# A change to a kernel

A Trainium2 kernel in raw Bass. Each change is traced through the code before it is run; then its result is given, and at the end why.

## The kernel

This version passes the check below. Parts that the changes do not touch are left out, as marked.

~~~python
from contextlib import ExitStack, contextmanager
import numpy as np
import concourse.bass as bass
from concourse import mybir
F32 = mybir.dt.float32
BF16 = mybir.dt.bfloat16
I32 = mybir.dt.int32
U32 = mybir.dt.uint32
ALU = mybir.AluOpType
ACT = mybir.ActivationFunctionType
AX = mybir.AxisListType
P = 128
SEQ = 64
LN_EPS = 1e-5
RSQRT_BITS = float(0x5F3759DF)
# ... lines 16 to 22 left out
UNROLL = 4
GROUP = 4
PEEL = 8
class Kept:
    def __init__(self, tiles):
        self.tiles = tiles
@contextmanager
def stage_semaphores(nc):
    made = []
    def new(name):
        made.append(nc.alloc_semaphore(name))
        return made[-1]
    yield new
    numbers = sorted(s.num for s in made)
    while numbers:
        n = next((n for n in range(1, len(numbers)) if numbers[n] != numbers[0] + n), len(numbers))
        nc.gpsimd.sem_clear(range(numbers[0], numbers[0] + n))
        numbers = numbers[n:]
    for s in made:
        nc.release_semaphore(s)
def pipeline(eng, tiles, step, lag, unroll=UNROLL, peel=PEEL):
    body = (tiles - peel) // unroll
    for i in range(peel):
        step(i, i % unroll)
    with eng.Fori(0, body) as j:
        for u in range(unroll):
            step(j * unroll + (peel + u), u)
    for i in range(peel + body * unroll, tiles + lag):
        step(i, i % unroll)
def late(t, n):
    return not isinstance(t, int) or t >= n
def has(t, tiles):
    return not isinstance(t, int) or 0 <= t < tiles
def bc(ap, axis, n):
    return ap.unsqueeze(axis).to_broadcast([*ap.shape[:axis], n, *ap.shape[axis:]])
def keep_with_stats(dve, row, kept, st, mv, kept_mv, t, st_ready, mv_ready, mv_kept):
    dve.bn_stats(st, row).then_inc(st_ready, 1)
    dve.wait_ge(st_ready, t + 1)
    dve.tensor_scalar(kept, row, 1.0, None, ALU.mult)
    dve.bn_aggr(mv, st).then_inc(mv_ready, 1)
    dve.wait_ge(mv_ready, t + 1)
    dve.tensor_scalar(kept_mv, mv, 1.0, None, ALU.mult).then_inc(mv_kept, 1)
def group_pipeline(eng, tiles, step, lag):
    pipeline(eng, tiles // GROUP, step, lag, 2, 6)
def group(g):
    return bass.ds(g * GROUP, GROUP)
class LoadedStats:
    def __init__(self, dve, k, st, sems, first, count, fetch):
        self.dve, self.k, self.st, self.first, self.count, self.fetch = dve, k, st, first, count, fetch
        self.sums_ready, self.mv_ready, self.newton = sems
    def sums(self, n):
        dve, k = self.dve, self.k
        self.fetch(self.first + n)
        if n >= 2:
            dve.wait_ge(self.mv_ready, n - 1)
        for m in range(GROUP):
            op = dve.bn_stats(self.st[:, n % 2, m], k.x_res[:, (self.first + n) * GROUP + m])
        op.then_inc(self.sums_ready, 1)
    def aggregate(self, n):
        dve, k = self.dve, self.k
        dve.wait_ge(self.sums_ready, n + 1)
# ... lines 84 to 101 stand in the diff
        op = dve.tensor_scalar(to[:, n], k.x_res[:, t], k.ln_scale[:, bass.ds(t, 1)], k.ln_shift[:, bass.ds(t, 1)],
                               ALU.mult, ALU.add)
    return op
class GroupStats:
    def __init__(self, dve, tiles, row, all_stats, st, mv, st_ready, mv_ready, mv_kept):
        self.dve, self.groups, self.row, self.all_stats, self.st, self.mv = dve, tiles // GROUP, row, all_stats, st, mv
        self.st_ready, self.mv_ready, self.mv_kept = st_ready, mv_ready, mv_kept
    def by_row(self, g, v):
        for n in range(GROUP):
            op = self.dve.bn_stats(self.st[:, v, n], self.row[:, v, n])
        op.then_inc(self.st_ready, 1)
    def keep_and_aggregate(self, made, v):
        kept = made - 1
        if has(made, self.groups):
            self.dve.wait_ge(self.st_ready, made + 1)
            if late(made, 2):
                self.dve.wait_ge(self.mv_kept, made - 1)
        if has(kept, self.groups):
            self.dve.wait_ge(self.mv_ready, kept + 1)
            self.dve.tensor_scalar(self.all_stats[:, group(kept)], self.mv[:, 1 - v], 1.0, None, ALU.mult)\
                .then_inc(self.mv_kept, 1)
        if has(made, self.groups):
# ... lines 124 to 144 stand in the diff
    count = [0]
    def op(instruction):
        count[0] += 1
        instruction.then_inc(done, 1)
        dve.wait_ge(done, count[0])
    op(dve.tensor_tensor(part[:, 0], halves[:, :, 1], halves[:, :, 4], ALU.subtract))
    op(dve.tensor_tensor(part[:, 1], halves[:, :, 1], halves[:, :, 4], ALU.add))
    op(dve.tensor_tensor(part[:, 2], halves[:, :, 2], halves[:, :, 5], ALU.add))
    op(dve.scalar_tensor_tensor(out=part[:, 3], in0=part[:, 0], scalar=0.25, in1=part[:, 0], op0=ALU.mult, op1=ALU.mult))
    op(dve.scalar_tensor_tensor(out=mean_var[:, :, 1], in0=part[:, 2], scalar=1.0 / P, in1=part[:, 3],
                                op0=ALU.mult, op1=ALU.add))
    op(dve.tensor_scalar(mean_var[:, :, 0], part[:, 1], 0.5, None, ALU.mult))
    layer_norm_scales(dve, k, mean_var, scale, shift, newton)
def small_head_attention(nc, k, name, cross):
    NT = k.tiles
    SLOTS = 8
    scale = float(1.0 / np.sqrt(D0))
    wq, wk, wv, bq, bk, bv = ((k.x_wq, k.x_wk, k.x_wv, k.x_bq, k.x_bk, k.x_bv_rows) if cross else
                              (k.a_wq, k.a_wk, k.a_wv, k.a_bq, k.a_bk, k.a_bv))
    with ExitStack() as c:
        def sb(n, shape, dt=F32):
            return c.enter_context(nc.sbuf_tensor(f"{name}_{n}", shape, dt))
        def ps(n, shape):
            return c.enter_context(nc.psum_tensor(f"{name}_{n}", shape, F32))
        new_sem = c.enter_context(stage_semaphores(nc))
        def sem(n):
            return new_sem(f"{name}_{n}")
        xn = sb("xn", [P, 2, P])
        xt = sb("xt", [P, 2, P])
        k_sb = sb("k", [P, 2, P])
        q_sb = sb("q", [P, 2, P])
        decay_all = None if cross else sb("decay_all", [P, GRP, SEQ])
        km = sb("km", [P, 2, GRP, P])
        vbd = sb("vbd", [P, SLOTS, 2, PAIRS, 2, D0 + 1])
# ... lines 179 to 183 left out
        ctx_t = sb("ctx_t", [P, 4, P]) if cross else None
# ... lines 185 to 189 left out
        zero_rows = None if cross else sb("zero_rows", [P, ZEROED, P])
# ... lines 191 to 200 left out
        newton, from_halves = sem("newton"), sem("from_halves")
# ... lines 202 to 216 left out
        LAST = 8
# ... lines 218 to 220 left out
        def _(sp):
            if not cross:
# ... lines 223 to 235 left out
            pipeline(sp, NT, load_ctx, 0)
        if cross:
# ... lines 238 to 240 left out
        def _(pool):
            if cross:
                pool.memset(mean_rows[:], 1.0 / P).then_inc(folds_begun, 1)
            pool.memset(vbd[:], 0.0).then_inc(setup, 1)
            if not cross:
# ... lines 246 to 260 left out
            def add_bias(t, v):
                if cross:
# ... lines 263 to 269 left out
            def step(i, u):
                for stage, behind in ((split_heads, 3), (add_bias, 8), (subtract_max, 4)):
                    if has(i - behind, NT):
                        stage(i - behind, (u - behind) % SLOTS)
            pipeline(pool, NT, step, LAST, SLOTS, 2 * SLOTS)
        @block.tensor
        def _(pe):
            if cross:
# ... lines 278 to 289 left out
            def project(t, v):
# ... lines 291 to 296 left out
                if cross:
                    pe.wait_ge(ctx_loaded[v % 4], 16 + 4 * (t - v % 4))
                kv = ctx_t[:, v % 4] if cross else xt[:, v % 2]
# ... lines 300 to 350 left out
            def step(i, u):
                for stage, behind in ((scores, 4), (project, 2), (o_transpose, 8), (x_transpose, 1), (p_transpose, 6),
                                      (out_project, 8), (values, 7)):
                    if cross and stage in (o_transpose, out_project):
                        continue
                    if has(i - behind, NT):
                        stage(i - behind, (u - behind) % SLOTS)
            pipeline(pe, NT, step, LAST, SLOTS, 2 * SLOTS)
        @block.scalar
        def _(act):
            act.wait_ge(setup, 2)
            def normalise(t, v):
                if late(t, 2):
                    act.wait_ge(xt_made, t - 1)
                act.activation(xn[:, v % 2], k.x_res[:, t], ACT.Identity, scale=k.ln_scale[:, bass.ds(t, 1)],
                               bias=k.ln_shift[:, bass.ds(t, 1)]).then_inc(xn_ready, 1)
            def x_copy(t, v):
                act.wait_ge(xt_made, t + 1)
                if late(t, 2):
                    act.wait_ge(kv_made, t - 1)
                act.copy(xt[:, v % 2], xt_ps).then_inc(xt_ready, 1)
            def kv_copy(t, v):
                act.wait_ge(kv_made, t + 1)
                if late(t, 2):
                    act.wait_ge(km_ready, t - 1)
                act.activation(k_sb[:, v % 2], ps_kv[:, 0], ACT.Identity, bias=bk[:]).then_inc(k_ready, 1)
                if late(t, SLOTS):
                    act.wait_ge(o_made, t - SLOTS + 1)
                act.copy(vbd[:, v, :, :, :, 0:D0], ps_kv[:, 1:3].rearrange("p b (n h d) -> p b n h d", h=2, d=D0))\
                   .then_inc(v_ready, 1)
            def exponential(t, v):
                act.wait_ge(sub_ready, t + 1)
                act.activation(sd[:, v % 4], sd[:, v % 4], ACT.Exp, scale=scale).then_inc(p_ready, 1)
            def p_copy(t, v):
                act.wait_ge(pt_made, t + 1)
                if late(t, 2):
                    act.wait_ge(o_made, t - 1)
                act.copy(pt[:, v % 2], pt_ps).then_inc(pt_ready, 1)
            def o_copy(t, v):
                act.wait_ge(ot_made, t + 1)
                if has(t + 7, NT):
                    act.wait_ge(xt_made, t + 8)
                if late(t, 2):
                    act.wait_ge(y_made, t - 1)
                act.activation(ot_sb[:, v % 2], ot_ps, ACT.Identity, bias=bv[:]).then_inc(ot_ready, 1)
            def step(i, u):
                for stage, behind in ((exponential, 5), (o_copy, 8), (x_copy, 1), (kv_copy, 2), (p_copy, 6),
                                      (normalise, 0)):
                    if cross and stage is o_copy:
# ... lines 400 to 406 stand in the diff
        def _(dve):
            norm = ((k.o_mean_var, k.o_scale[:], k.o_shift[:]) if cross else
                    (k.mean_var, k.ln_scale[:], k.ln_shift[:]))
            if cross:
                dve.tensor_scalar(gain[:], k.x_wo[:], k.x_ln_g[:], None, ALU.mult).then_inc(gained, 1)
                dve.tensor_copy(shift_rows[:], k.x_ln_b[:].to_broadcast([P, P])).then_inc(gained, 1)
                dve.wait_ge(means_made, 1)
                dve.tensor_tensor(k.x_wo_centred[:], gain[:], ps_y[:, 0:P], ALU.subtract).then_inc(centred, 1)
                dve.tensor_tensor(k.x_bo_all[:], k.x_bo[:], ps_y[:, P:2 * P], ALU.add).then_inc(centred, 1)
                dve.tensor_tensor(k.f0_rw_centred[:], k.f0_rw[:], ps_y[:, 2 * P:2 * P + NE], ALU.subtract)\
                   .then_inc(centred, 1)
            def softmax(t, v):
                dve.wait_ge(s_made, t + 1)
                if late(t, 4):
                    dve.wait_ge(pt_made, t - 3)
                if cross:
                    for g in range(H0 // GRP):
                        masked = dve.scalar_tensor_tensor(out=sd[:, v % 4, GRP * g:GRP * (g + 1)],
                                                          in0=bc(k.mask_all[:, t], 1, GRP), scalar=NEG,
                                                          in1=s_ps[:, g].rearrange("p (h s) -> p h s", s=SEQ),
                                                          op0=ALU.mult, op1=ALU.add)
                        if g == 1:
                            masked.then_inc(half_taken, 1)
                    masked.then_inc(s_taken, 1)
                else:
                    by_group = sd[:, v % 4].rearrange("p (g h) s -> p g (h s)", h=GRP)
                    decays = bc(decay_all[:].rearrange("p h s -> p (h s)"), 1, 2)
                    dve.tensor_tensor(by_group[:, 0:2], s_ps[:, 0:2], decays, ALU.mult).then_inc(half_taken, 1)
                    dve.tensor_tensor(by_group[:, 2:4], s_ps[:, 2:4], decays, ALU.mult).then_inc(s_taken, 1)
                dve.wait_ge(s_taken, t + 1)
                dve.tensor_reduce(mx[:, v % 4], sd[:, v % 4], AX.X, ALU.max).then_inc(mx_ready, 1)
            def q_copy(t, v):
                dve.wait_ge(q_made, t + 1)
                if late(t, 2):
                    dve.wait_ge(s_made, t - 1)
                dve.tensor_scalar(q_sb[:, v % 2], ps_q[:, 0:P], bq[:], None, ALU.add).then_inc(q_ready, 1)
            def divide(t, v):
                dve.wait_ge(o_made, t + 1)
                dve.reciprocal(rec[:, v % 2], o_ps[:, :, D0]).then_inc(rec_ready, 1)
                if late(t, 2):
                    dve.wait_ge(o_kept if cross else ot_made, t - 1)
                dve.wait_ge(rec_ready, t + 1)
                dve.tensor_tensor(o_sb[:, v % 2], o_ps[:, :, 0:D0], rec[:, v % 2].unsqueeze(2).to_broadcast([P, H0, D0]),
                                  ALU.mult).then_inc(o_ready, 1)
            def residual(t, v):
                if cross:
                    dve.wait_ge(o_kept, t + 1)
                else:
                    dve.wait_ge(xb_ready, t + 1)
                    dve.wait_ge(y_made, t + 1)
                    dve.tensor_tensor(k.x_res[:, t], y_ps, xb[:, v % 2], ALU.add).then_inc(x_added, 1)
            def sums(t, v):
                if not cross:
                    dve.wait_ge(x_added, t + 1)
                dve.bn_stats(halves[:, t], (k.o_all if cross else k.x_res)[:, t]).then_inc(summed, 1)
            def make_mask(t, v):
                if not late(t, 4):
                    dve.wait_ge(mask_loaded, 16)
                dve.scalar_tensor_tensor(out=k.mask_all[:, bass.ds(t - 3, 4)], in0=k.mask_in[:, bass.ds(t - 3, 4)],
                                         scalar=0.0, in1=bc(k.future[:], 1, 4), op0=ALU.is_equal, op1=ALU.max)
            if not cross:
                dve.tensor_scalar(decay_all[:], bc(k.decay[:], 1, GRP), 1.0, None, ALU.mult).then_inc(decay_ready, 1)
                dve.wait_ge(decay_ready, 1)
            rest = LoadedStats(dve, k, rest_st, (rest_sums, rest_ready, rest_newton), NT // GROUP // 2, NT // GROUP // 2,
                               lambda g: dve.wait_ge(k.x_loaded[g], 16))
            def step(i, u):
                for stage, behind in ((softmax, 4), (residual, 8), (sums, 8), (q_copy, 2), (divide, 7)):
                    if has(i - behind, NT):
# ... lines 475 to 481 stand in the diff
            scales_from_halves(dve, k, halves[:], *norm, from_halves, newton)
def project_and_score(nc, k):
    NT = k.tiles
    NG = NT // GROUP
    with ExitStack() as c:
        def sb(n, shape, dt=F32):
            return c.enter_context(nc.sbuf_tensor(f"xp_{n}", shape, dt))
        def banks(n):
            return [c.enter_context(nc.psum_tensor(f"xp_{n}{u}", [P, GROUP, P], F32)) for u in range(2)]
        new_sem = c.enter_context(stage_semaphores(nc))
        def sem(n):
            return new_sem(f"xp_{n}")
        ROWS = [P, 2, GROUP, P]
        ot, xb, xt = sb("ot", ROWS), sb("xb", ROWS), sb("xt", ROWS)
        halves = sb("halves", [P, NT, 6])
        ps_t, ps_y, ps_x, ps_l = banks("t"), banks("y"), banks("x"), banks("l")
        l_ps = [ps_l[u][:].rearrange("p n c -> p (n c)")[:, 0:GROUP * NE] for u in range(2)]
        ot_made, ot_ready, y_made = sem("ot_made"), sem("ot_ready"), sem("y_made")
        xb_ready, x_added, summed = sem("xb_ready"), sem("x_added"), sem("summed")
        xt_made, xt_ready, l_made, l_kept = sem("xt_made"), sem("xt_ready"), sem("l_made"), sem("l_kept")
        newton, from_halves, scored = sem("newton"), sem("from_halves"), sem("scored")
        block = c.enter_context(nc.Block())
        def rows(g):
            return slice(g * GROUP, (g + 1) * GROUP)
        @block.gpsimd
        def _(pool):
            for g in range(NG):
                if g >= 2:
                    pool.wait_ge(x_added, g - 1)
                pool.tensor_tensor(xb[:, g % 2], k.x_res[:, rows(g)], bc(k.x_bo_all[:], 1, GROUP), ALU.add)\
                    .then_inc(xb_ready, 1)
        @block.tensor
        def _(pe):
# ... lines 515 to 574 left out
        def _(dve):
# ... lines 576 to 592 left out
            scales_from_halves(dve, k, halves[:], k.mean_var, k.ln_scale[:], k.ln_shift[:], from_halves, newton)
            dve.wait_ge(l_kept, NG)
            finish_scores(dve, k, k.f0_rb, scored)
def finish_scores(dve, k, bias, scored):
    E = [P, k.tiles, NE]
    dve.tensor_tensor(k.logits[:], k.logits[:], k.ln_scale[:].unsqueeze(2).to_broadcast(E), ALU.mult).then_inc(scored, 1)
    dve.wait_ge(scored, 1)
    dve.tensor_tensor(k.logits[:], k.logits[:], bc(bias[:], 1, k.tiles), ALU.add).then_inc(scored, 1)
def set_up(nc, k):
    NT = k.tiles
    with ExitStack() as c:
        new_sem = c.enter_context(stage_semaphores(nc))
        def sem(n):
            return new_sem(f"su_{n}")
        dist = c.enter_context(nc.sbuf_tensor("su_dist", [P, SEQ], F32))
        dd = c.enter_context(nc.sbuf_tensor("su_dd", [P, 1], F32))
        dd_neg = c.enter_context(nc.sbuf_tensor("su_dd_neg", [P, 1], F32))
        dd_abs = c.enter_context(nc.sbuf_tensor("su_dd_abs", [P, 1], F32))
        st = c.enter_context(nc.sbuf_tensor("su_st", [P, 2, GROUP, 6], F32))
        loaded, dd_loaded = sem("loaded"), sem("dd_loaded")
        newton = sem("newton")
        dd_ready, dec, st_ready, mv_ready = sem("dd_ready"), sem("dec"), sem("st_ready"), sem("mv_ready")
        block = c.enter_context(nc.Block())
        @block.sync
        def _(sp):
            for n in range(NT // GROUP):
                sp.dma_start(k.x_res[:, n * GROUP:(n + 1) * GROUP],
                             k.in_x[n * GROUP:(n + 1) * GROUP].rearrange("n p c -> p n c")).then_inc(k.x_loaded[n], 16)
        @block.scalar
        def _(act):
            act.dma_start(dist[:], k.in_dist).then_inc(dd_loaded, 16)
            act.dma_start(dd[:], k.in_dd.to_broadcast([P, 1])).then_inc(dd_loaded, 16)
            for tile, src in k.first_loads:
                act.dma_start(tile, src).then_inc(loaded, 16)
            act.wait_ge(dd_ready, 2)
            act.activation(k.decay[:], dist[:], ACT.Exp, scale=dd_abs[:]).then_inc(dec, 1)
            act.wait_ge(loaded, 16 * len(k.first_loads))
        @block.vector
        def _(dve):
            dve.wait_ge(dd_loaded, 32)
            dve.tensor_scalar(dd_neg[:], dd[:], -1.0, None, ALU.mult).then_inc(dd_ready, 1)
            dve.wait_ge(dd_ready, 1)
# ... lines 635 to 641 stand in the diff
    NS = slots
    with ExitStack() as c:
        def sb(n, shape, dt=F32):
            return c.enter_context(nc.sbuf_tensor(f"{name}_{n}", shape, dt))
        new_sem = c.enter_context(stage_semaphores(nc))
        def sem(n):
            return new_sem(f"{name}_{n}")
        E = [P, NT, NE]
        m = sb("m", [P, top, NT])
        key = sb("key", E)
        first = sb("first", [P, NT])
        oh = [sb(f"oh{n}", E) for n in range(top)]
        rest = sb("rest", E)
        sel_bf = sb("sel_bf", E, BF16)
        total = sb("total", E)
        rank = sb("rank", E)
        slot_e = sb("slot_e", E)
        keep = sb("keep", E)
        tmp = sb("tmp", E)
        slot = sb("slot", [P, top, NT])
        slot_i = sb("slot_i", [P, top, NT], I32)
        part_i = sb("part_i", [P, 2, top, NT], I32)
        part = sb("part", [P, 2, top, NT], BF16)
        zeros = sb("zeros", [P, NT])
        small = sb("small", [P, 6, NE])
        small_i = sb("small_i", [P, 2, NE], I32)
        lists = 2
        index = sb("index", [P, P, NT], BF16)
        tile_number = sb("tile_number", [P, NT, NS], BF16) if top == 1 else None
        row_hot = [sb(f"row_hot{n}", [P, P, NT], BF16) for n in range(top)]
        tile_hot = sb("tile_hot", [P, NT, NS], BF16)
        listed = [sb(f"listed{n}", [P, NT, lists, NS], BF16) for n in range(top)]
        w = sb("w", [P, 3, NT])
        id_i = sb("id_i", [P, NS], I32)
# ... lines 676 to 696 left out
        def _(pool):
            if xn is not None:
                for g in range(half_groups):
                    if g >= RING:
                        pool.wait_ge(pool_stored[g % RING], 16 * (g // RING))
                    for n in range(GROUP):
                        t = g * GROUP + n
                        op = pool.tensor_scalar(xn[:, 0, g % RING, n], k.x_res[:, t], k.ln_scale[:, t:t + 1],
                                                k.ln_shift[:, t:t + 1], ALU.mult, ALU.add)
# ... lines 706 to 723 left out
        def _(act):
            if xn is not None:
                for g in range(half_groups):
                    if g >= RING:
                        act.wait_ge(act_stored[g % RING], 16 * (g // RING))
                    for n in range(GROUP):
                        t = (half_groups + g) * GROUP + n
                        op = act.activation(xn[:, 1, g % RING, n], k.x_res[:, t], ACT.Identity,
                                            scale=k.ln_scale[:, t:t + 1], bias=k.ln_shift[:, t:t + 1])
# ... lines 733 to 751 left out
        def _(dve):
            count = [0]
            def op(instruction):
                count[0] += 1
                instruction.then_inc(done, 1)
                dve.wait_ge(done, count[0])
# ... lines 758 to 760 left out
            for n in range(top):
# ... lines 762 to 765 left out
                op(dve.tensor_reduce(first[:], key[:], AX.X, ALU.min))
                op(dve.tensor_tensor(oh[n][:], key[:], all_e(first[:]), ALU.is_equal))
                if n == 0 and top == 2:
                    op(dve.scalar_tensor_tensor(out=rest[:], in0=oh[0][:], scalar=-3e38, in1=scores[:],
                                                op0=ALU.mult, op1=ALU.add))
                    scores = rest
# ... lines 772 to 805 left out
            op(dve.tensor_copy(part[:], part_i[:]))
            dve.wait_ge(index_loaded, 16 if top == 2 else 32)
            for n in range(top):
                for half, of in enumerate(HALVES):
                    op(dve.tensor_tensor(row_hot[n][:, :, of], index[:, :, of], bc(part[:, 1, n, of], 1, P), ALU.is_equal))
                    shape = [P, NT // 2, NS]
                    op(dve.tensor_tensor(tile_hot[:, of], bc(k.iota_s[:, 0:NS], 1, NT // 2),
                                         part[:, 0, n, of].unsqueeze(2).to_broadcast(shape), ALU.is_equal))
# ... lines 814 to 827 left out
            op(dve.tensor_scalar(k.gather_idx[:, 0:NS].bitcast(I32), id_i[:], NT * P - 1, None, ALU.bitwise_and))
# ... lines 829 to 831 left out
def two_expert_ffn(nc, k):
    NT = k.tiles
    with ExitStack() as c:
# ... lines 835 to 853 left out
        newton, added_up = sem("newton"), sem("added_up")
        st_ready, mv_ready = sem("st_ready"), sem("mv_ready")
# ... lines 856 to 919 left out
                    e = i - 1
                    act.wait_ge(h_made, e + 1)
                    if e >= 2:
                        act.wait_ge(hid_ready, e - 1)
                    act.activation(gate[:, e % 2], ps_h[e % 2][:, 1], ACT.Silu).then_inc(gate_ready, 1)
                if i >= 2:
                    e = i - 2
                    act.wait_ge(y_made, e + 1)
                    act.copy(y[:, HALVES * e:HALVES * (e + 1)].rearrange("p n c -> p (n c)"), ps_y[:, 0:CAP])\
                       .then_inc(y_ready, 1)
        @block.sync
        def _(sp):
            for e in range(NE):
                sp.wait_ge(added[e], 16 * HALVES)
            for g in range(k.choice_bufs):
                load_choices(sp, k, g)
        @block.vector
        def _(dve):
            for e in range(NE):
                dve.wait_ge(gate_ready, e + 1)
                if e >= 2:
                    dve.wait_ge(y_made, e - 1)
                dve.tensor_tensor(hid[:, e % 2], ps_h[e % 2][:, 0], gate[:, e % 2], ALU.mult).then_inc(hid_ready, 1)
            def add_choices(g):
                dve.wait_ge(k.choice_loaded[g], 32)
                for n in range(2):
                    if n:
                        dve.wait_ge(added_up, 1)
                    for m in range(GROUP):
                        t = g * GROUP + m
                        op = dve.scalar_tensor_tensor(out=k.x_res[:, t], in0=k.choice[:, g, n, m],
                                                      scalar=k.w_token[:, n, t:t + 1], in1=k.x_res[:, t],
                                                      op0=ALU.mult, op1=ALU.add)
# ... lines 953 to 959 stand in the diff
        tiles = slice(n * k.tiles + g * GROUP, n * k.tiles + (g + 1) * GROUP)
        sp.dma_start(k.choice[:, g % k.choice_bufs, n], k.choice_dram[tiles].rearrange("n p c -> p n c"))\
          .then_inc(k.choice_loaded[g % k.choice_bufs], 16)
def wide_head_attention(nc, k):
    NT = k.tiles
    QUADS = H1 // 4
    ROWS = D1 // 2
    scale = float(D1) ** -0.5
    with ExitStack() as c:
        def sb(n, shape, dt=F32):
            return c.enter_context(nc.sbuf_tensor(f"wa_{n}", shape, dt))
        def ps(n, shape):
            return c.enter_context(nc.psum_tensor(f"wa_{n}", shape, F32))
        new_sem = c.enter_context(stage_semaphores(nc))
        def sem(n):
            return new_sem(f"wa_{n}")
        xn = sb("xn", [P, 2, P])
        xt = sb("xt", [P, 2, P])
        rot = [sb(f"rot{n}", [P, 2, 2, QUADS, P]) for n in range(2)]
        cross = [sb(f"cross{n}", [P, 2, QUADS, P]) for n in range(2)]
        later_keys = sb("later_keys", [P, QUADS, SEQ])
        v_sb = sb("v", [P, 2, 2, PAIRS, D1])
        sd = sb("sd", [P, 2, H1, SEQ])
        mx = sb("mx", [P, 2, H1])
        total = sb("total", [P, 2, H1])
        rec = sb("rec", [P, 2, H1])
        pt = sb("pt", [P, 2, PAIRS, P])
        ot = sb("ot", [P, 2, PAIRS, P])
        xb = sb("xb", [P, 2, P])
        own_prod = sb("own_prod", [P, 2, P])
        halves = sb("halves", [P, NT, 6])
        rest_st = sb("rest_st", [P, 2, GROUP, 6])
        ps_qk = ps("ps_qk", [P, 2, 512])
# ... lines 993 to 997 left out
        newton, from_halves = sem("newton"), sem("from_halves")
        near_sems, mid_sems, far_sems = ([sem(f"{part}_{n}") for n in ("sums", "ready", "newton")]
                                         for part in ("near", "mid", "far"))
# ... lines 1001 to 1015 left out
        LAST = 4
        NG, NEAR, MID = NT // GROUP, 3, 6
        def weighed_in(i):
            return {0: [1], 1: [2, 3]}.get(i, [NEAR + i // 2] if i % 2 == 0 and NEAR + i // 2 < NG else [])
        def summed_in(i):
            return [NEAR + i // 2 - 1] if i % 2 == 0 and 4 <= i < 2 * (NG - NEAR) + 2 else []
# ... lines 1022 to 1030 left out
        def _(pool):
            def rotate(n):
                def stage(t, v):
                    pool.wait_ge(crossed[n], t + 1)
                    pool.tensor_tensor(rot[n][:, v % 2], rot[n][:, v % 2], cross[n][:], ALU.add)\
# ... lines 1036 to 1059 left out
            def step(i, u):
                for stage, behind in ((rotate(1), 2), (divide, 3), (add_bias, 4), (own_product, 5), (rotate(0), 1),
                                      (subtract_max, 2)):
                    if stage is subtract_max and isinstance(i, int):
# ... lines 1064 to 1067 left out
            pipeline(pool, NT, step, LAST + 1, 2, 30)
        @block.tensor
        def _(pe):
# ... lines 1071 to 1143 left out
            def step(i, u):
# ... lines 1145 to 1148 left out
            pipeline(pe, NT, step, LAST, 2, 8)
        @block.scalar
        def _(act):
            def normalise(t, v):
                if late(t, 2):
                    act.wait_ge(xt_made, t - 1)
                act.activation(xn[:, v % 2], k.x_res[:, t], ACT.Identity, scale=k.ln_scale[:, bass.ds(t, 1)],
                               bias=k.ln_shift[:, bass.ds(t, 1)]).then_inc(xn_ready, 1)
# ... lines 1157 to 1166 left out
            def exponential(t, v):
                act.wait_ge(sub_ready, t + 1)
                act.activation(sd[:, v], sd[:, v], ACT.Exp, scale=scale).then_inc(e_ready, 1)
# ... lines 1170 to 1179 left out
            def weigh(g):
                slot = g % k.choice_bufs
                act.wait_ge(k.choice_loaded[slot], 32 * (g // k.choice_bufs + 1))
                for n in range(2):
                    for m in range(GROUP):
                        t = g * GROUP + m
                        op = act.activation(k.choice[:, slot, n, m], k.choice[:, slot, n, m], ACT.Copy,
                                            scale=k.w_token[:, n, t:t + 1])
                op.then_inc(weighed, 1)
            def step(i, u):
                if isinstance(i, int) and i == GROUP:
                    act.wait_ge(near_sems[2], 12)
                if isinstance(i, int) and i == GROUP * (1 + NEAR):
                    act.wait_ge(mid_sems[2], 12)
                if isinstance(i, int) and i == GROUP * (1 + NEAR + MID) - 1:
                    act.wait_ge(far_sems[2], 12)
                for stage, behind in ((o_copy, 4), (v_copy, 2), (normalise, 0), (x_copy, 0), (p_copy, 3), (exponential, 2)):
                    if stage is p_copy and isinstance(i, int):
# ... lines 1198 to 1201 left out
            pipeline(act, NT, step, LAST, 2, 40)
        @block.vector
        def _(dve):
            def rotate(n):
                def stage(t, v):
# ... lines 1207 to 1214 left out
                    dve.tensor_tensor(cross[n][:, 0], src[:, 1], bc(k.neg_sin[:], 1, QUADS), ALU.mult)
                    dve.tensor_tensor(cross[n][:, 1], src[:, 0], bc(k.sin[:], 1, QUADS), ALU.mult)\
# ... lines 1217 to 1221 left out
                    dve.wait_ge(pt_made, t - 1)
                dve.tensor_tensor(sd[:, v].rearrange("p (h j) s -> p h (j s)", h=4), scores_ps,
                                  bc(later_keys[:].rearrange("p j s -> p (j s)"), 1, 4), ALU.add).then_inc(s_taken, 1)
            def maximum(t, v):
                dve.wait_ge(s_taken, t + 1)
                dve.tensor_reduce(mx[:, v], sd[:, v], AX.X, ALU.max).then_inc(mx_ready, 1)
            def add_up(t, v):
                dve.wait_ge(e_ready, t + 1)
                if late(t, 2):
                    dve.wait_ge(rec_ready, t - 1)
                dve.tensor_reduce(total[:, v % 2], sd[:, v], AX.X, ALU.add).then_inc(total_ready, 1)
                dve.wait_ge(total_ready, t + 1)
                if late(t, 2):
                    dve.wait_ge(p_ready, t - 1)
                dve.reciprocal(rec[:, v % 2], total[:, v % 2]).then_inc(rec_ready, 1)
            def residual(t, v):
                dve.wait_ge(xb_ready, t + 1)
                dve.wait_ge(y_made, t + 1)
                dve.tensor_tensor(k.x_res[:, t], ps_o[:, 0, 0], xb[:, v % 2], ALU.add).then_inc(x_added, 1)
                dve.wait_ge(x_added, t + 1)
                dve.bn_stats(halves[:, t], k.x_res[:, t]).then_inc(summed, 1)
            def own_sum(t, v):
                dve.wait_ge(own_made, t + 1)
                dve.tensor_reduce(k.own_raw[:, bass.ds(t, 1)], own_prod[:, v % 2], AX.X, ALU.add).then_inc(own_ready, 1)
            dve.tensor_scalar(later_keys[:], bc(k.future[:], 1, QUADS), NEG, None, ALU.mult).then_inc(mask_made, 1)
            dve.wait_ge(mask_made, 1)
            def combine(g):
                dve.wait_ge(paired, g)
                tiles = slice(g * GROUP, (g + 1) * GROUP)
                dve.tensor_tensor(k.x_res[:, tiles], k.x_res[:, tiles], k.choice[:, g % k.choice_bufs, 0], ALU.add)\
                   .then_inc(combined, 1)
            def combined_wait(g):
                dve.wait_ge(combined, g)
# ... lines 1255 to 1260 stand in the diff
                        stage(i - behind, (u - behind) % 2)
                when(rotate(0), 1)
                if isinstance(i, int) and i in (1, 2):
                    combine(1 if i == 1 else 3)
                    near.sums(0 if i == 1 else 2)
                when(residual, 4)
                when(own_sum, 5)
                when(mask, 2)
                when(maximum, 2)
# ... lines 1270 to 1276 stand in the diff
                    near.sums(1)
                    near.aggregate(0)
                if isinstance(i, int):
                    for g in summed_in(i):
                        combine(g)
                when(add_up, 2)
                if isinstance(i, int):
                    for g in summed_in(i):
                        part = mid if g <= NEAR + MID else far
# ... lines 1286 to 1294 stand in the diff
    NT = k.tiles
    NG = NT // GROUP
    with ExitStack() as c:
        def sb(n, shape, dt=F32):
            return c.enter_context(nc.sbuf_tensor(f"cs_{n}", shape, dt))
        def banks(n):
            return [c.enter_context(nc.psum_tensor(f"cs_{n}{u}", [P, 512], F32)) for u in range(2)]
        new_sem = c.enter_context(stage_semaphores(nc))
        def sem(n):
            return new_sem(f"cs_{n}")
        cs, ctx_t = sb("cs", [P, 2, GROUP, P]), sb("ctx_t", [P, 2, GROUP, P])
        e, att = sb("e", [P, 2, GROUP, SEQ]), sb("att", [P, 2, GROUP, SEQ])
        total, rec = (sb(n, [P, 2, GROUP]) for n in ("total", "rec"))
        neg_mx, own, w_shift = sb("neg_mx", [P, NT]), sb("own", [P, NT]), sb("w_shift", [P, NT])
        wc_sum = sb("wc_sum", [P, 1])
        xn = sb("xn", [P, 2, GROUP, P])
        mean_rows, bl_rows = sb("mean_rows", [P, P]), sb("bl_rows", [P, P])
        ps_x, ps_s, ps_a = banks("x"), banks("s"), banks("a")
        ps_f = c.enter_context(nc.psum_tensor("cs_f", [P, 512], F32))
        s_ps = [ps_s[u][:, 0:GROUP * SEQ].rearrange("p (n s) -> p n s", s=SEQ) for u in range(2)]
        ctx_loaded = [sem(f"ctx_loaded{n}") for n in range(2)]
        xn_ready, xt_made, xt_ready, cs_ready = sem("xn_ready"), sem("xt_made"), sem("xt_ready"), sem("cs_ready")
        s_made, mx_ready, e_ready = sem("s_made"), sem("mx_ready"), sem("e_ready")
        own_scaled, wc_summed, shifted = sem("own_scaled"), sem("wc_summed"), sem("shifted")
        rec_ready, att_ready, at_made, at_ready = sem("rec_ready"), sem("att_ready"), sem("at_made"), sem("at_ready")
        b3_ready, fold_inputs, mean_made, rw_ready = sem("b3_ready"), sem("fold_inputs"), sem("mean_made"), sem("rw_ready")
        folds_made, folds_kept = sem("folds_made"), sem("folds_kept")
        nc.scalar.preload_act_table(ACT.Exp)
        block = c.enter_context(nc.Block())
        def rows(g):
            return slice(g * GROUP, (g + 1) * GROUP)
        @block.sync
        def _(sp):
            for g in range(NG):
# ... lines 1329 to 1335 left out
        def _(pool):
            pool.memset(mean_rows[:], 1.0 / P).then_inc(fold_inputs, 1)
            pool.tensor_copy(bl_rows[:], k.l1_bl_col[:].to_broadcast([P, P])).then_inc(fold_inputs, 1)
            pool.tensor_tensor(k.ln_std[:], k.ln_var[:], k.ln_scale[:], ALU.mult)
            pool.tensor_tensor(own[:], k.own_raw[:], k.ln_scale[:], ALU.mult).then_inc(own_scaled, 1)
# ... lines 1341 to 1416 left out
        def _(dve):
# ... lines 1418 to 1420 left out
            def normalise(g):
                if g >= 2:
                    dve.wait_ge(xt_made, g - 1)
                for n in range(GROUP):
                    t = g * GROUP + n
                    xn_of = k.xn_first[:, g, n] if g < k.first_groups else xn[:, g % 2, n]
                    op = dve.tensor_scalar(xn_of, k.x_res[:, t], k.ln_scale[:, t:t + 1], k.ln_shift[:, t:t + 1],
# ... lines 1428 to 1461 left out
            dve.scalar_tensor_tensor(out=w_shift[:], in0=k.ln_shift[:], scalar=wc_sum[:], in1=neg_mx[:],
# ... lines 1463 to 1467 left out
def context_mix(nc, k):
    NT = k.tiles
    NG = NT // GROUP
    with ExitStack() as c:
# ... lines 1472 to 1502 left out
        newton, from_halves, bl_added, scored = (sem(n) for n in ("newton", "from_halves", "bl_added", "scored"))
# ... lines 1504 to 1626 left out
        def _(dve):
# ... lines 1628 to 1690 left out
            scales_from_halves(dve, k, halves[:], k.mean_var, k.ln_scale[:], k.ln_shift[:], from_halves, newton)
            dve.wait_ge(bl_added, 1)
            finish_scores(dve, k, k.f1_rb, scored)
def one_expert_ffn(nc, k, out_rows):
    NT = k.tiles
    NS = NT + NE - 1
    FF = 4
    with ExitStack() as c:
# ... lines 1699 to 1744 left out
        def _(pe):
            def step(i, u):
# ... lines 1747 to 1769 left out
            pipeline(pe, NS, step, 4)
        @block.scalar
        def _(act):
            def step(i, u):
# ... lines 1774 to 1787 left out
            pipeline(act, NS, step, 3)
        @block.vector
        def _(dve):
            def step(i, u):
# ... lines 1792 to 1809 left out
            pipeline(dve, NS, step, 4)
# ... lines 1811 to 1813 left out
def build(nc, a):
    NT = a["x"].shape[0]
    k = Kept(NT)
    with ExitStack() as outer:
# ... lines 1818 to 1839 left out
        def first(n, shape, dt=F32, src=None):
# ... lines 1841 to 1843 left out
        k.x_res = first("x_res", [P, NT, P])
        k.mean_var = first("mean_var", [P, NT, 2])
        k.ln_scale = first("ln_scale", [P, NT])
        k.ln_shift = first("ln_shift", [P, NT])
        k.ln_var = first("ln_var", [P, NT])
        k.ln_square = first("ln_square", [P, NT])
        k.ln_part = first("ln_part", [P, 4, NT])
        k.ident = first("ident", [P, P], src=a["ident"])
        k.future = first("future", [P, SEQ], BF16, src=a["future"])
# ... lines 1853 to 1860 left out
        k.before = later("before", [P, P], BF16, src=a["before"])
# ... lines 1862 to 1870 left out
        k.tile_expert = later("tile_expert", [P, slots], I32)
# ... lines 1872 to 1884 left out
        for n, part in enumerate(("l1_b_cq", "l1_b_c", "l1_b_q")):
            k.later_loads.append((k.l1_b3_parts[:, n:n + 1], rows(part)))
# ... lines 1887 to 1902 left out
        with ExitStack() as moe0:
# ... lines 1904 to 1908 left out
            with ExitStack() as layer0:
# ... lines 1910 to 1924 left out
                with ExitStack() as mask:
                    k.mask_in = res("mask_in", [P, NT, SEQ], I32, stack=mask)
                    small_head_attention(nc, k, "sa", cross=False)
# ... lines 1928 to 1931 left out
                small_head_attention(nc, k, "ca", cross=True)
# ... lines 1933 to 1961 left out
    NT = B * SEQ // P
# ... lines 1963 to 2038 left out
    NT = a["x"].shape[0]
# ... lines 2040 to 2047 left out
~~~

## The check

Each version is built for the chip and then run in the instruction-level simulator with its race detector on. The run must end, and the outputs must be finite and agree with the reference within bounds. A version can fail by a data race, a semaphore race, a deadlock, NaN or inf, wrong values, a read of memory that it has not written, or a refusal by the build. The simulator fills memory that was never written with NaN and refuses most reads of bytes that still belong to an earlier tile.

## Change 1, to the kernel above

~~~diff
--- before.py
+++ after.py
@@ -84,18 +84,19 @@
         for m in range(GROUP):
             op = dve.bn_aggr(k.mean_var[:, (self.first + n) * GROUP + m], self.st[:, n % 2, m])
         op.then_inc(self.mv_ready, 1)
-    def scales(self):
+    def scales(self, part):
         dve, k = self.dve, self.k
         tiles = slice(self.first * GROUP, (self.first + self.count) * GROUP)
-        dve.wait_ge(self.mv_ready, self.count)
-        layer_norm_scales(dve, k, k.mean_var[:, tiles], k.ln_scale[:, tiles], k.ln_shift[:, tiles], self.newton)
+        if part == 0:
+            dve.wait_ge(self.mv_ready, self.count)
+        layer_norm_scales_part(dve, k, k.mean_var[:, tiles], k.ln_scale[:, tiles], k.ln_shift[:, tiles], self.newton, part)
     def step(self, n):
         if n < self.count:
             self.sums(n)
-        if n:
+        if 1 <= n <= self.count:
             self.aggregate(n - 1)
-        if n == self.count:
-            self.scales()
+        if n >= self.count:
+            self.scales(n - self.count)
 def normalise_group(dve, k, g, to):
     for n in range(GROUP):
         t = g * GROUP + n
@@ -124,21 +125,30 @@
             for n in range(GROUP):
                 op = self.dve.bn_aggr(self.mv[:, v, n], self.st[:, v, n])
             op.then_inc(self.mv_ready, 1)
-def layer_norm_scales(dve, k, mean_var, scale, shift, newton):
+PARTS = 5
+def layer_norm_scales_part(dve, k, mean_var, scale, shift, newton, part):
     tiles = mean_var.shape[1]
     ve, square = k.ln_var[:, 0:tiles], k.ln_square[:, 0:tiles]
-    count = [0]
-    def op(instruction):
-        count[0] += 1
-        instruction.then_inc(newton, 1)
-        dve.wait_ge(newton, count[0])
-    op(dve.tensor_scalar(ve, mean_var[:, :, 1], LN_EPS, None, ALU.add))
-    op(dve.tensor_scalar(scale.bitcast(I32), ve.bitcast(I32), -0.5, RSQRT_BITS, ALU.mult, ALU.add))
-    for _ in range(3):
-        op(dve.tensor_tensor(square, scale, scale, ALU.mult))
-        op(dve.scalar_tensor_tensor(out=square, in0=square, scalar=-0.5, in1=ve, op0=ALU.mult, op1=ALU.mult))
-        op(dve.scalar_tensor_tensor(out=scale, in0=square, scalar=1.5, in1=scale, op0=ALU.add, op1=ALU.mult))
-    op(dve.scalar_tensor_tensor(out=shift, in0=mean_var[:, :, 0], scalar=-1.0, in1=scale, op0=ALU.mult, op1=ALU.mult))
+    if part == 0:
+        dve.tensor_scalar(ve, mean_var[:, :, 1], LN_EPS, None, ALU.add).then_inc(newton, 1)
+        dve.wait_ge(newton, 1)
+        dve.tensor_scalar(scale.bitcast(I32), ve.bitcast(I32), -0.5, RSQRT_BITS, ALU.mult, ALU.add).then_inc(newton, 1)
+    elif part < PARTS - 1:
+        made = 2 + 3 * (part - 1)
+        dve.wait_ge(newton, made)
+        dve.tensor_tensor(square, scale, scale, ALU.mult).then_inc(newton, 1)
+        dve.wait_ge(newton, made + 1)
+        dve.scalar_tensor_tensor(out=square, in0=square, scalar=-0.5, in1=ve, op0=ALU.mult, op1=ALU.mult).then_inc(newton, 1)
+        dve.wait_ge(newton, made + 2)
+        dve.scalar_tensor_tensor(out=scale, in0=square, scalar=1.5, in1=scale, op0=ALU.add, op1=ALU.mult).then_inc(newton, 1)
+    else:
+        dve.wait_ge(newton, 11)
+        dve.scalar_tensor_tensor(out=shift, in0=mean_var[:, :, 0], scalar=-1.0, in1=scale, op0=ALU.mult, op1=ALU.mult)\
+           .then_inc(newton, 1)
+        dve.wait_ge(newton, 12)
+def layer_norm_scales(dve, k, mean_var, scale, shift, newton):
+    for part in range(PARTS):
+        layer_norm_scales_part(dve, k, mean_var, scale, shift, newton, part)
 def scales_from_halves(dve, k, halves, mean_var, scale, shift, done, newton):
     tiles = halves.shape[1]
     part = k.ln_part[:, :, 0:tiles]
@@ -400,7 +410,7 @@
                         continue
                     if has(i - behind, NT):
                         stage(i - behind, (u - behind) % SLOTS)
-                if not cross and isinstance(i, int) and i == 12:
+                if not cross and isinstance(i, int) and i == 2 * SLOTS - 1:
                     act.wait_ge(rest_newton, 12)
             pipeline(act, NT, step, LAST, SLOTS, 2 * SLOTS)
         @block.vector
@@ -475,7 +485,7 @@
                         stage(i - behind, (u - behind) % SLOTS)
                 if not cross and u % 4 == 3 and has(i, NT):
                     make_mask(i, u)
-                if not cross and isinstance(i, int) and 3 <= i <= 3 + rest.count:
+                if not cross and isinstance(i, int) and 3 <= i < 3 + rest.count + PARTS:
                     rest.step(i - 3)
             pipeline(dve, NT, step, LAST, SLOTS, 2 * SLOTS)
             dve.wait_ge(summed, NT)
@@ -635,7 +645,7 @@
             dve.tensor_tensor(dd_abs[:], dd[:], dd_neg[:], ALU.min).then_inc(dd_ready, 1)
             loaded_stats = LoadedStats(dve, k, st, (st_ready, mv_ready, newton), 0, NT // GROUP // 2,
                                        lambda g: dve.wait_ge(k.x_loaded[g], 16))
-            for n in range(loaded_stats.count + 1):
+            for n in range(loaded_stats.count + PARTS):
                 loaded_stats.step(n)
 def chosen_slots(nc, k, name, top, slots, xn_dram=None):
     NT = k.tiles
@@ -953,7 +963,7 @@
                     op.then_inc(added_up, 1)
                 dve.wait_ge(added_up, 2)
             first = LoadedStats(dve, k, st, (st_ready, mv_ready, newton), 0, 1, add_choices)
-            for n in range(first.count + 1):
+            for n in range(first.count + PARTS):
                 first.step(n)
 def load_choices(sp, k, g):
     for n in range(2):
@@ -1255,6 +1265,7 @@
             near = LoadedStats(dve, k, rest_st, near_sems, 1, NEAR, combined_wait)
             mid = LoadedStats(dve, k, rest_st, mid_sems, 1 + NEAR, MID, combined_wait)
             far = LoadedStats(dve, k, rest_st, far_sems, 1 + NEAR + MID, NG - 1 - NEAR - MID, combined_wait)
+            mid.last_step, far.last_step = (next(i for i in range(NT) if g in summed_in(i)) for g in (NEAR + MID, NG - 1))
             def step(i, u):
                 def when(stage, behind):
                     if has(i - behind, NT):
@@ -1270,7 +1281,8 @@
                 if isinstance(i, int) and i == 2:
                     near.aggregate(1)
                     near.aggregate(2)
-                    near.scales()
+                    near.scales(0)
+                    near.scales(1)
                 when(rotate(1), 1)
                 if isinstance(i, int) and i == 1:
                     combine(2)
@@ -1286,9 +1298,17 @@
                         n = g - part.first
                         part.sums(n)
                         part.aggregate(n)
-                        if n == part.count - 1:
-                            part.scales()
-            pipeline(dve, NT, step, LAST + 1, 2, 30)
+                if isinstance(i, int) and i == 2:
+                    near.scales(2)
+                if isinstance(i, int) and i == 3:
+                    near.scales(3)
+                    near.scales(4)
+                if isinstance(i, int) and mid.last_step < i <= mid.last_step + 2:
+                    for n in ((0, 1), (2, 3, 4))[i - mid.last_step - 1]:
+                        mid.scales(n)
+                if isinstance(i, int) and far.last_step < i <= far.last_step + PARTS:
+                    far.scales(i - far.last_step - 1)
+            pipeline(dve, NT, step, LAST + 1, 2, 34)
             dve.wait_ge(summed, NT)
             scales_from_halves(dve, k, halves[:], k.mean_var, k.ln_scale[:], k.ln_shift[:], from_halves, newton)
 def context_scores(nc, k):
~~~

### Trace

1. Hunks in order.
 - `LoadedStats.scales(part)` and `step`: one call becomes five; `mv_ready` is waited on in part 0 only.
 - `layer_norm_scales_part`: `k.ln_var`, `k.ln_square`, scale, shift, `newton`.
 - Small-head ACT: the wait on `rest_newton` moves from step 12 to step 15.
 - Small-head DVE: `rest.step` runs for `3 <= i < 3 + rest.count + PARTS`.
 - `set_up` and `two_expert_ffn`: the loops become `count + PARTS`.
 - Wide head: `mid.last_step` and `far.last_step` are added; near's scales split over steps 2 and 3, mid's over two steps, far's over five; the DVE peel goes from 30 to 34.

2. Semaphore counts of the new function. Part 0 increments `newton` twice (1, 2). Parts 1, 2, 3 have `made = 2 + 3 * (part - 1)` = 2, 5, 8, and three increments each, reaching 5, 8, 11. Part 4 waits for 11 and increments to 12. The old code gave 1 + 1 + 9 + 1 = 12, so every consumer's constant 12 still fits.

3. Same-engine hazards. Does each read after write on DVE have a wait, now that parts are apart? The Trainium skill's Vector engine page says that its drain does not make a same-engine read-after-write safe, so a semaphore is needed. Part 0's second op reads `ve` after `wait_ge(newton, 1)`. Part 1 begins with `wait_ge(newton, 2)` before reading `scale`. The two later ops wait for `made + 1` and `made + 2`. Part 4 waits for 11 before it reads the final `scale`. `mean_var` is covered by `dve.wait_ge(self.mv_ready, self.count)` in part 0. Every pair has its wait.

4. `step` and its loops. In `set_up`, with count c, n runs 0..c+4. n = c does `aggregate(c - 1)` and `scales(0)`; n = c + 4 does `scales(4)`. `1 <= n <= self.count` stops further aggregation. In `two_expert_ffn`, c = 1 and n = 0..5: sums at 0, aggregate and part 0 at 1, part 4 at 5. Complete.

5. Shared scratch. All calls use `k.ln_var[:, 0:tiles]` and `k.ln_square[:, 0:tiles]`. Can two multi-step calculations interleave? In the wide head near ends at step 3, mid begins after `mid.last_step`, and far begins after `far.last_step`, which is later. In the small head `rest` ends within the peel, before `scales_from_halves` after the pipeline. No interleaving is printed.

6. Small head. NT is not printed. For NT = 64, `rest.count` is 64 // 4 // 2 = 8, so `rest.step` runs for i = 3..15, all below the peel of 16, and part 4 falls in DVE step 15. ACT waits at the end of its step 15. Does DVE step 15 need ACT step 16?
 - softmax(11) needs scores from k of tile 11, copied at ACT step 13.
 - q_copy(13) needs `xt` 13, copied at ACT step 14.
 - divide(8) needs `pt` 8, copied at ACT step 14.
 - residual(7) needs `ot_ready` for tile 7, from `o_copy` at ACT step 15, issued before the wait.
 So nothing there closes a cycle, and the first read of a `rest` tile's scale is at tile 32.

7. Wide head, near. Parts 0 and 1 follow `near.aggregate(2)` at i = 2, part 2 comes late in i = 2, and parts 3 and 4 at the end of i = 3. ACT waits `near_sems[2], 12` at the start of i = 4. DVE step 3 contains `when(add_up, 2)`, tile 1, which waits `e_ready` 2. That is `exponential` of tile 1, at ACT step 3 (`(exponential, 2)`), already issued before step 4's wait. On the printed lines this leaves one step of room.

8. Wide head, mid. `summed_in(i)` gives `[NEAR + i // 2 - 1]` for even i. For g = NEAR + MID = 9: 3 + i // 2 - 1 = 9 gives i = 14. So `mid.last_step` = 14, whatever NT is as long as group 9 is there. The condition `mid.last_step < i <= mid.last_step + 2` admits i = 15 with parts (0, 1) and i = 16 with parts (2, 3, 4). After step 15 `mid_sems[2]` stands at 5; it reaches 12 only at the end of DVE step 16.

9. Who waits on it? ACT's `step` starts with `if isinstance(i, int) and i == GROUP * (1 + NEAR)`, 4 * 4 = 16, then `act.wait_ge(mid_sems[2], 12)`. ACT's peel is 40, so i = 16 is an int and the wait is real. It stands before the `for stage, behind in (...)` loop, so no stage of ACT step 16 has been issued. Before the change `part.scales()` ran inside DVE step 14, two steps ahead.

10. Can DVE reach the end of step 16 while ACT sits at the start of its step 16? DVE step 16 contains `when(add_up, 2)`, ahead of the new lines, with t = 14. It begins `dve.wait_ge(e_ready, t + 1)`, so it needs `e_ready` >= 15. `exponential` is the only printed increment of `e_ready`, one per tile, and tile 14 runs at ACT step 14 + 2 = 16. By the end of ACT step 15 the last tile is 13, so `e_ready` = 14. DVE stops at `add_up(14)` with `mid_sems[2]` at 5, while ACT waits there for 12. Both queues issue in program order, so neither can pass its wait.

11. Could an unseen line break this? The gap in ACT's loop begins under `if stage is p_copy and isinstance(i, int)`, after the wait at the top of the step. The `add_up` line and the wait in `add_up` are printed. A second strand of the cycle is residual(12) at DVE step 16, which needs `y_made` 13, with `o_copy` of tile 12 also in ACT step 16.

12. Far. With NT = 64, NG = 16 and group 15 is at i = 26, so parts run at i = 27..31, inside the peel of 34, and ACT waits at i = 39. Far would be in time.

13. Weighing. Counts, scratch and the other consumers hold. The mid split moves the last increments to DVE step 16, behind an `add_up` that needs ACT step 16, whose first instruction waits for those increments. This is fixed by program order on every schedule, so the run should stop in the wide-head attention, with ACT and DVE waiting on each other.

Verdict before the run: it deadlocks (chance of passing: 3 in 100).

### Result

The version deadlocked.

~~~text
DeadlockException: Deadlock detected!
simulate(): machine quiescent with 45 timeline(s) still parked — deadlock:
  core 0 I-10111: parked on SemWait { wait: SyncWait { sync_type: semaphore, id: 206, ant_name: Some("wa_mid_newton"), wait_mode: sem_ge_imm, wait_value: Some(12), wait_reg: None }, receive_overhead_ns: 4 }
  core 0 I-11216: parked on SemWait { wait: SyncWait { sync_type: semaphore, id: 238, ant_name: Some("wa_y_made"), wait_mode: sem_ge_imm, wait_value: Some(13), wait_reg: None }, receive_overhead_ns: 7 }
  core 0 I-7767: parked on SemWait { wait: SyncWait { sync_type: semaphore, id: 212, ant_name: Some("wa_combined"), wait_mode: sem_ge_imm, wait_value: Some(10), wait_reg: None }, receive_overhead_ns: 0 }
  core 0 I-7983: parked on SemWait { wait: SyncWait { sync_type: semaphore, id: 210, ant_name: Some("wa_weighed"), wait_mode: sem_ge_imm, wait_value: Some(11), wait_reg: None }, receive_overhead_ns: 35 }
[cut]
~~~

## Trying a fix

Steps 8 to 11 found this: ACT is parked on `wa_mid_newton` for 12, and the wait on `wa_y_made` for 13 is residual(12) of step 11. Both mid portions must move one DVE step earlier, since `normalise` of tile 16 needs the wait where it stands.

~~~diff
--- before.py
+++ after.py
@@ -1304,6 +1304,6 @@
                     near.scales(3)
                     near.scales(4)
-                if isinstance(i, int) and mid.last_step < i <= mid.last_step + 2:
-                    for n in ((0, 1), (2, 3, 4))[i - mid.last_step - 1]:
+                if isinstance(i, int) and mid.last_step <= i < mid.last_step + 2:
+                    for n in ((0, 1), (2, 3, 4))[i - mid.last_step]:
                         mid.scales(n)
                 if isinstance(i, int) and far.last_step < i <= far.last_step + PARTS:
~~~

Parts 0 and 1 now follow the last aggregate in DVE step 14, and parts 2 to 4 end step 15. That step's `add_up(13)` and residual(11) need only ACT step 15, ahead of the wait, so 12 is reachable. Counts and memory stay the same, and far starts later on the scratch. The room is one step, as for near; left-out PE and Pool lines, or a hidden later fault, are the remaining risk. Chance of passing: 90 in 100.

The patched version passed the check.

The pass confirms that ending mid in DVE step 15 clears the deadlock; it was not run on a chip. The patch cures the fault and keeps the split, but mid now ends one step after its last group instead of two. "Both mid portions must move" is too strong: parts 0 and 1 could stay in step 15 if parts 2 to 4 joined them. Tying `y_made` to the `o_copy` of ACT steps 15 and 16 rests on left-out lines.

## Why change 1 failed

The deciding rule comes from the code: on in-order queues, an increment placed behind a wait that needs the other queue's next step cannot feed a wait at that step's head. Before the change all of mid's scales ran in DVE step 14, ahead of such a wait. On a chip the waits would likewise never be met; the hang page of the Trainium skill lists unsatisfiable semaphore waits as a hang.

The trace in hindsight. Steps 8 to 10 decided it: 14 as mid's last step, 5 against 12, and ACT's wait at the head of step 16. One point in step 10 is false: "DVE stops at `add_up(14)`". DVE stops earlier, likely at `residual(12)`, and `combine(10)` stands between that and `add_up`, with `wa_combined` 10 still awaited. Step 11 has the earlier stop, yet as a "second strand"; its link from `o_copy` to `y_made` rests on left-out lines. Steps 6 and 12 assume NT = 64, which is not printed. The patched version keeps the other splits, so its pass settles the doubts on near, far and the small head for that check.

To carry over. When work is spread over later steps of a software pipeline, compare the step of its last increment with the step whose head waits for it, and check whether the producing queue must first pass a wait that is fed, directly or through another queue, by work that stands behind the waiting instruction.
